# A change to a kernel

A Trainium2 kernel in Tile for eight cores. Each change is traced through the code before it is run; then its result is given, and at the end why.

## The inputs

From the reference program:

~~~python
kernel_name = 'mk_adj_ffn_d2_adj_r2_eb4aef'
~~~

The reference program's inputs, by name, type and shape, before any split over the cores:

~~~text
x: bfloat16 [8192, 128]
adj: bfloat16 [8192, 8192]
L0_gnn_W: bfloat16 [128, 128]
L0_ffn_gate_w: bfloat16 [128, 8]
L0_ffn_gate_b: bfloat16 [8]
L0_ffn_W1: bfloat16 [8, 128, 256]
L0_ffn_b1: bfloat16 [8, 256]
L0_ffn_W2: bfloat16 [8, 256, 128]
L0_ffn_b2: bfloat16 [8, 128]
L1_gnn_weight: bfloat16 [256, 128]
L1_gnn_bias: bfloat16 [128]
L1_ffn_Wg: bfloat16 [128, 8]
L1_ffn_bg: bfloat16 [8]
L1_ffn_W1: bfloat16 [8, 128, 256]
L1_ffn_b1: bfloat16 [8, 256]
L1_ffn_W2: bfloat16 [8, 256, 128]
L1_ffn_b2: bfloat16 [8, 128]
~~~

## The kernel

This version passes the check below.

~~~python
import concourse.bass as bass
import concourse.tile as tile
from concourse import mybir
BF = mybir.dt.bfloat16
F32 = mybir.dt.float32
ALU = mybir.AluOpType
ACTF = mybir.ActivationFunctionType
ET = mybir.EngineType
AXX = mybir.AxisListType.X
GROUPS = [list(range(8))]
P = 128
NT = 8
NR = 8
EPS = 1e-5
AB = 24
STAGES = [(t, 0, 4) for t in range(6)] + [(6, 0, 2), (6, 2, 2), (7, 0, 2), (7, 2, 2)]
def input_shard_spec():
    return {"adj": (("core_a", "core_b", "hbm"), None)}
def kernel(tc, ins, outs):
    nc = tc.nc
    x, adj, out = ins["x"], ins["adj"], outs[0]
    PE, DVE, ACT, POOL = nc.tensor, nc.vector, nc.scalar, nc.gpsimd
    with (
        tc.sbuf_pool(name="const", bufs=1) as cp,
        tc.sbuf_pool(name="keep", bufs=1) as kp,
        tc.psum_pool(name="acc", bufs=1) as accp,
        tc.psum_pool(name="ph", bufs=3) as php,
        tc.psum_pool(name="py", bufs=2) as pyp,
        tc.psum_pool(name="misc", bufs=1) as mp,
        tc.sbuf_pool(name="small", bufs=2) as sp,
        tc.manual_schedule(engines={ET.PE, ET.DVE, ET.Activation, ET.Pool, ET.SP}),
    ):
        adjT = kp.tile([P, NT, 32, P], F32, name="adjT")
        adjv = adjT[:].bitcast(BF).rearrange("p t b (m q) -> p t b m q", q=2)
        xown = kp.tile([P, NT, P], BF, name="xown")
        xcur = kp.tile([P, NT, P], F32, name="xcur")
        xs = kp.tile([P, NR, NT, P], BF, name="xs")
        yall = xs
        ymine = kp.tile([P, NT, P], BF, name="ymine")
        dis = kp.tile([P, NT], F32, name="dis")
        oall = adjT[:, 0, :, :].bitcast(BF).rearrange("p b m -> p (b m)").rearrange(
            "p (r i d) -> p r i d", r=NR, i=NT)
        omine = ymine
        r0 = nc.sync.partition_id() * 1024
        nc.sync.dma_start(out=xown[:].rearrange("p (g q) d -> p g (q d)", q=2),
                          in_=x[bass.ds(r0, 1024), :].rearrange("(g p q) d -> p g (q d)", p=P, q=2))
        idf = cp.tile([P, P], F32, name="idf")
        idb = cp.tile([P, P], BF, name="idb")
        POOL.memset(idf[:], 0.0)
        POOL.affine_select(out=idf[:], in_=idf[:], compare_op=ALU.not_equal, fill=1.0,
                           base=0, pattern=[[-1, P]], channel_multiplier=1)
        mhalf = cp.tile([P, 8], F32, name="mhalf")
        POOL.memset(mhalf[:], -0.5)
        onec = cp.tile([P, 1], BF, name="onec")
        DVE.memset(onec[:], 1.0)
        ones1 = cp.tile([1, P], BF, name="ones1")
        DVE.memset(ones1[:], 1.0)
        def rstd(dst, var):
            n = var.shape[1]
            POOL.tensor_scalar(dst, var, EPS, None, ALU.add)
            POOL.tensor_tensor(dst, dst, mhalf[:, 0:n], ALU.pow)
        def ln_tile(mv, i, src):
            bn_one(mv, i, src)()
        def bn_one(mv, i, src):
            st = sp.tile([P, 6], F32, name="bnst", bufs=4)
            DVE.bn_stats(st[:], src)
            return lambda: DVE.bn_aggr(mv[:, i, :], st[:])
        def ln_pair(mv, i, srcs):
            for f in [bn_one(mv, i + n, srcs[n]) for n in range(2)]:
                f()
            rstd(mv[:, i:i + 2, 1], mv[:, i:i + 2, 1])
        w0T = cp.tile([P, P], BF, name="w0T")
        w1g = cp.tile([P, 2, P], BF, name="w1g")
        biasg = cp.tile([1, P], BF, name="biasg")
        W1_0 = cp.tile([P, 8, 256], BF, name="W1_0")
        W2_0 = cp.tile([P, 8, 256], BF, name="W2_0")
        wv = xs[:, :, 0:4, :].rearrange("p g j d -> p g (j d)")
        W1 = [W1_0[:], wv[:, :, 0:256]]
        W2 = [W2_0[:], wv[:, :, 256:512]]
        GW = [cp.tile([P, 8], F32, name=f"GW_{l}") for l in range(2)]
        GB = [cp.tile([P, 8], F32, name=f"GB_{l}") for l in range(2)]
        B1 = [cp.tile([P, 16], F32, name=f"B1_{l}") for l in range(2)]
        B2 = [cp.tile([8, P], BF, name=f"B2_{l}") for l in range(2)]
        zrow = cp.tile([1, 512], BF, name="zrow")
        names = [("L0_ffn_gate_w", "L0_ffn_gate_b", "L0_ffn_W1", "L0_ffn_b1", "L0_ffn_W2", "L0_ffn_b2"),
                 ("L1_ffn_Wg", "L1_ffn_bg", "L1_ffn_W1", "L1_ffn_b1", "L1_ffn_W2", "L1_ffn_b2")]
        raww = cp.tile([P, P], BF, name="raww")
        rawg = [cp.tile([P, 8], BF, name=f"rawg{l}") for l in range(2)]
        rawgb = [cp.tile([1, 8], BF, name=f"rawgb{l}") for l in range(2)]
        rawb = [cp.tile([16, P], BF, name=f"rawb{l}") for l in range(2)]
        dn = cp.tile([P, NT], F32, name="dn")
        cwd = nc.dram_tensor("cw_rows", [2, 2, 8, 512], BF)
        def small_loads():
            yield raww[:], ins["L0_gnn_W"][:, :]
            yield w1g[:], ins["L1_gnn_weight"].rearrange("(t p) f -> p t f", p=P)
            yield biasg[:], ins["L1_gnn_bias"].rearrange("(o f) -> o f", o=1)
            for l in range(2):
                g, gb, a, b, c, d = names[l]
                yield rawg[l][:], ins[g][:, :]
                yield rawgb[l][:], ins[gb].rearrange("(o f) -> o f", o=1)
                yield rawb[l][:], ins[b].rearrange("e (t p) -> (e t) p", p=P)
                yield B2[l][:], ins[d][:, :]
        smalls = small_loads()
        def load_small(n):
            for _ in range(n):
                nxt = next(smalls, None)
                if nxt is not None:
                    nc.sync.dma_start(out=nxt[0], in_=nxt[1])
        def prep_small():
            pw = php.tile([P, P], BF, name="pw", tag="ph")
            PE.transpose(pw[:, 0:P], raww[:], idb[:])
            ACT.copy(w0T[:], pw[:, 0:P])
            yield
            for l in range(2):
                POOL.tensor_copy(GW[l][:], rawg[l][:])
                pg = php.tile([P, 8], F32, name="pg", tag="ph")
                PE.matmul(pg[:], lhsT=ones1[:], rhs=rawgb[l][:], start=True, stop=True)
                ACT.copy(GB[l][:], pg[:])
                yield
                pb = php.tile([P, 16], BF, name="pb", tag="ph")
                PE.transpose(pb[:, 0:16], rawb[l][:], idb[0:16, 0:16])
                ACT.copy(B1[l][:], pb[:, 0:16])
                yield
        def load_weights(l, q):
            q.dma_start(out=W1[l], in_=ins[names[l][2]].rearrange("e d h -> d e h"))
            for t in range(2):
                q.dma_start(out=W2[l][:, :, t * P:(t + 1) * P],
                                  in_=ins[names[l][4]].rearrange("e (t p) d -> t p e d", p=P)[t])
        acc = accp.tile([P, 2, 512], F32, name="acc0", tag="acc")
        with (
            tc.sbuf_pool(name="stage", bufs=4) as stp,
            tc.sbuf_pool(name="pha", bufs=1) as pa,
        ):
            junk = pa.tile([P, 2, AB * 32], BF, name="junk")
            dstat = pa.tile([P, 3, P], F32, name="dstat")
            rsA = pa.tile([P, NT, 4], F32, name="rsA")
            adjr = adj.rearrange("(t u m) (a j) -> t u a m j", u=4, m=32, a=4)
            stages = {}
            def load(t):
                for u in range(4):
                    st = stp.tile([P, 2048], BF, name="st")
                    nc.sync.dma_start(out=st[:], in_=adjr[t, u])
                    stages[t, u] = st
            def flip(t, u):
                st = stages.pop((t, u))
                DVE.transpose(adjT[:, t, :, 32 * u:32 * u + 32],
                              st[:].bitcast(F32).rearrange("p (r b k) -> p b r k", r=2, k=16))
                ACT.activation(junk[:], st[:].rearrange("p (r f) -> p r f", r=2)[:, :, 0:AB * 32],
                               ACTF.Copy, accum_out=rsA[:, t, u:u + 1])
            def slots(s):
                t, u0, nu = STAGES[s]
                return [(4 * t + u, q, xs[:, 4 * (t % 2) + u, 2 * (t // 2) + q, :])
                        for u in range(u0, u0 + nu) for q in range(2)]
            fill = []
            def drain(cols, least=0):
                least = cols - least
                while fill and cols > 0:
                    n, f = fill.pop(0)
                    f()
                    cols -= n
                if cols > least:
                    pw = php.tile([P, 512], F32, name="pwarm", tag="ph")
                while cols > least:
                    PE.matmul(pw[:], lhsT=idb[:], rhs=adjv[:, 0, 0:4, :, 0], start=True, stop=True)
                    cols -= 512
            def old_new(s):
                t, u0, nu = STAGES[s]
                c0, w = 32 * u0, 32 * nu
                def piece(b, q, xsl):
                    def f():
                        PE.matmul(acc[:, t // 4, (t % 4) * P + c0:(t % 4) * P + c0 + w], lhsT=xsl,
                                  rhs=adjv[:, t, b, c0:c0 + w, q], start=False, stop=False)
                    return f
                for j in sorted(scaled):
                    for sl in slots(j):
                        fill.append((w, piece(*sl)))
            scaled, summed = set(), set()
            def new_k(s):
                t, u0, nu = STAGES[max(summed)]
                end = 32 * (u0 + nu)
                full = t + 1 if end == P else t
                def piece(n, b, q, xsl, last):
                    def f():
                        for h in range(2):
                            a, z = 4 * h, min(4 * h + 4, full)
                            if z > a:
                                PE.matmul(acc[:, h, 0:(z - a) * P], lhsT=xsl, rhs=adjv[:, a:z, b, :, q],
                                          start=False, stop=last)
                        if full == t:
                            o = (t % 4) * P
                            PE.matmul(acc[:, t // 4, o:o + end], lhsT=xsl, rhs=adjv[:, t, b, 0:end, q],
                                      start=False, stop=False)
                    return f
                sl = slots(s)
                for n, (b, q, xsl) in enumerate(sl):
                    fill.append((full * P + (end if full == t else 0),
                                 piece(n, b, q, xsl, s == len(STAGES) - 1 and n == len(sl) - 1)))
                scaled.add(s)
            ccm = tc.collective(replica_groups=GROUPS, shared_outs=[dstat[:], xs[:]], sems=len(STAGES) + 1)
            cc = ccm.__enter__()
            sems = cc.sems
            load(0)
            load(1)
            DVE.memset(zrow[:], 0.0)
            for h in range(2):
                PE.matmul(acc[:, h, :], lhsT=zrow[:, 0:P], rhs=zrow[:], start=True, stop=False)
            warm = sp.tile([P, 1], F32, name="warm")
            ACT.activation(warm[:], mhalf[:, 0:1], ACTF.Gelu)
            mv0 = sp.tile([P, NT, 2], F32, name="mv0")
            for h in range(2):
                for f in [bn_one(mv0, i, xown[:, i, :]) for i in range(4 * h, 4 * h + 4)]:
                    f()
                rstd(mv0[:, 4 * h:4 * h + 4, 1], mv0[:, 4 * h:4 * h + 4, 1])
            flip(0, 0)
            for i in range(NT):
                DVE.tensor_scalar(ymine[:, i, :], xown[:, i, :], mv0[:, i, 0:1], mv0[:, i, 1:2],
                                  ALU.subtract, ALU.mult)
            incx = cc.remote_dma_broadcast_einops(xs[:], ymine[:], remote_sem=sems[-1],
                                                  repeat="R (g k) t d -> S (R k) g t d", sizes={"g": 8})
            flip(0, 1)
            selw = cp.tile([P, 32], F32, name="selw")
            DVE.tensor_reduce(selw[:], idf[:].rearrange("p (a m) -> p m a", a=4), AXX, ALU.add)
            gsel = cp.tile([P, 8], F32, name="gsel")
            DVE.tensor_reduce(gsel[:].rearrange("p (u q) -> p u q", q=2),
                              idf[:].rearrange("p (u k q) -> p u q k", u=4, q=2), AXX, ALU.add)
            ksel = cp.tile([P, 16], F32, name="ksel")
            DVE.tensor_reduce(ksel[:], idf[:].rearrange("p (u k q) -> p k u q", u=4, q=2),
                              mybir.AxisListType.XY, ALU.add)
            DVE.tensor_copy(idb[:], idf[:])
            pds, pscs, rows, cols = {}, {}, {}, {}
            def ev_sum(s):
                t, u0, nu = STAGES[s]
                a, z = 32 * u0, 32 * (u0 + nu)
                pd = pds[s] = php.tile([P, 1], F32, name="pd", tag="ph")
                for b in range(AB, 32):
                    for q in range(2):
                        PE.matmul(pd[a:z], lhsT=adjv[:, t, b, a:z, q], rhs=onec[:],
                                  start=(b == AB and q == 0), stop=False)
                for u in range(u0, u0 + nu):
                    PE.matmul(pd[32 * u:32 * u + 32], lhsT=selw[:], rhs=rsA[:, t, u:u + 1],
                              start=False, stop=True, tile_position=(0, 32 * u))
                old_new(s)
                summed.add(s)
            def ev_deg(s):
                t, u0, nu = STAGES[s]
                a, z = 32 * u0, 32 * (u0 + nu)
                deg = sp.tile([P, 1], F32, name="deg")
                DVE.tensor_copy(deg[a:z], pds[s][a:z])
                POOL.tensor_tensor(dn[a:z, t:t + 1], deg[a:z], mhalf[a:z, 0:1], ALU.pow)
            def ev_psc(s):
                t, u0, nu = STAGES[s]
                a, z = 32 * u0, 32 * (u0 + nu)
                dk = sp.tile([P, 16], F32, name="dk")
                DVE.tensor_scalar(dk[a:z], ksel[a:z], dn[a:z, t:t + 1], None, ALU.mult)
                psc = pscs[s] = pyp.tile([8, 16], F32, name="psc", tag="py")
                PE.matmul(psc[0:2 * nu], lhsT=gsel[a:z, 2 * u0:2 * u0 + 2 * nu], rhs=dk[a:z], start=True, stop=True)
            def ev_row(s):
                t, u0, nu = STAGES[s]
                row = sp.tile([8, 16], F32, name="row")
                ACT.copy(row[0:2 * nu], pscs[s][0:2 * nu])
                dt = dstat[32 * (s % 4):32 * (s % 4) + 2 * nu, s // 4, :]
                inc = cc.remote_dma_broadcast_einops(dt, row[0:2 * nu], remote_sem=sems[s], repeat="R g k -> S g (R k)")
                if s == 0:
                    cc.wait_inc(sems[-1], incx, acquire=[xs[:]])
                cc.wait_inc(sems[s], inc, acquire=[dt])
            def ev_pcol(s):
                t, u0, nu = STAGES[s]
                pcol = cols[s] = mp.tile([P, 8], F32, name="pcol", tag="misc")
                p0, n = 32 * (s % 4), 2 * nu
                PE.transpose(pcol[:, 0:n], dstat[p0:p0 + n, s // 4, :], idf[p0:p0 + n, p0:p0 + n])
            def ev_scale(s):
                n = 2 * STAGES[s][2]
                col = sp.tile([P, 8], F32, name="col")
                DVE.tensor_copy(col[:, 0:n], cols[s][:, 0:n])
                for n, (b, q, xsl) in enumerate(slots(s)):
                    eng = POOL if s < 6 and n >= 5 else DVE
                    eng.tensor_scalar(xsl, xsl, col[:, n:n + 1], None, ALU.mult)
                new_k(s)
            def ev_dis(t):
                h0 = 64 * (t % 2)
                pdis = pyp.tile([P, 2], F32, name="pdis", tag="py")
                for q in range(2):
                    PE.matmul(pdis[h0:h0 + 64, q:q + 1],
                              lhsT=idf[:].rearrange("p (k q) -> p q k", q=2)[:, q, :], rhs=dn[:, t:t + 1],
                              start=True, stop=True)
                ACT.copy(dis[h0:h0 + 64, 2 * (t // 2):2 * (t // 2) + 2], pdis[h0:h0 + 64, :])
            prep = prep_small()
            order = [(t, u) for t in range(NT) for u in range(4)]
            end = {s: 4 * t + u0 + nu - 1 for s, (t, u0, nu) in enumerate(STAGES)}
            LS = len(STAGES) - 1
            for n, (t, u) in enumerate(order):
                if u == 0:
                    if t + 2 < NT:
                        load(t + 2)
                    if t:
                        load_small(3)
                if n >= 2:
                    flip(t, u)
                for s in range(LS + 1):
                    when = (0, 0, 1, 1, 2, 2) if s >= 6 else (0, 0, 1, 1, 3, 3)
                    for f, d in zip((ev_sum, ev_deg, ev_psc, ev_row, ev_pcol, ev_scale), when):
                        if n == end[s] + d and not (s == LS and f is not ev_sum):
                            f(s)
                if u == 3 and t >= 1:
                    ev_dis(t - 1)
                if n >= 21:
                    next(prep, None)
                drain(2900 if n >= 16 else 2000, 1200 if n >= 12 else 0)
            s = LS
            ev_deg(s)
            drain(1500)
            ev_psc(s)
            ev_row(s)
            ev_dis(NT - 1)
            load_weights(0, nc.scalar)
            drain(4500)
            ev_pcol(s)
            drain(10 ** 9)
            ev_scale(s)
            drain(10 ** 9)
            ccm.__exit__(None, None, None)
        with (
            tc.sbuf_pool(name="hid", bufs=8) as hp,
            tc.sbuf_pool(name="cwb", bufs=4) as cbp,
            tc.sbuf_pool(name="work", bufs=2) as wk,
        ):
            class Half:
                pass
            def unpermute(half, a):
                aggT = wk.tile([P, 512], BF, name="aggT")
                ACT.copy(aggT[:].rearrange("d (g q p) -> d g q p", g=2, q=2),
                         a[:, half, :].rearrange("d (g p q) -> d g q p", g=2, q=2))
                return aggT
            def norm_in(half, upd, mix=()):
                S = Half()
                S.half, S.h, S.cb = half, {}, {}
                mv = sp.tile([P, 4, 2], F32, name="mv")
                mix = list(mix)
                def other(n):
                    for f in mix[:n]:
                        f()
                    del mix[:n]
                for i in (0, 2):
                    upd(i)
                    upd(i + 1)
                    ln_pair(mv, i, [xcur[:, half * 4 + i + n, :] for n in range(2)])
                    other(3)
                S.xf = []
                for i in range(4):
                    xf = wk.tile([P, P], F32, name="xf", bufs=4)
                    DVE.tensor_scalar(xf[:], xcur[:, half * 4 + i, :], mv[:, i, 0:1], mv[:, i, 1:2],
                                      ALU.subtract, ALU.mult)
                    S.xf.append(xf)
                    other(2)
                other(100)
                return S
            def norm_T(S):
                pt = php.tile([P, 4, P], F32, name="ptn", tag="ph")
                for i in range(4):
                    PE.transpose(pt[:, i, :], S.xf[i][:], idf[:])
                S.xb = wk.tile([P, 512], BF, name="xnT")
                S.xf4 = wk.tile([P, 4, P], F32, name="xfT", bufs=1)
                DVE.tensor_copy(S.xb[:], pt[:].rearrange("p a b -> p (a b)"))
                ACT.copy(S.xf4[:], pt[:])
            def bc(ap):
                return ap.unsqueeze(2).broadcast_to([P, 4, 8])
            def logits(l, S):
                S.pl = mp.tile([P, 4, 8], F32, name="pl", tag="misc")
                for i in range(4):
                    PE.matmul(S.pl[:, i, :], lhsT=S.xf4[:, i, :], rhs=GW[l][:], start=True, stop=True)
            def route(l, S):
                lg = sp.tile([P, 4, 8], F32, name="lg")
                top = sp.tile([P, 4, 8], F32, name="top")
                cw = sp.tile([P, 4, 8], F32, name="cw")
                out = [lambda: DVE.tensor_tensor(lg[:], S.pl[:], GB[l][:].unsqueeze(1).broadcast_to([P, 4, 8]), ALU.add)]
                def tops():
                    for i in range(4):
                        DVE.max(top[:, i, :], lg[:, i, :])
                out.append(tops)
                if l == 0:
                    sh = sp.tile([P, 4, 8], F32, name="sh")
                    th = sp.tile([P, 4, 8], F32, name="th")
                    ex = sp.tile([P, 4, 8], F32, name="ex")
                    m = sp.tile([P, 4, 8], F32, name="m")
                    ssum = sp.tile([P, 4], F32, name="ssum")
                    rsum = sp.tile([P, 4], F32, name="rsum")
                    def a1():
                        DVE.tensor_tensor(sh[:], lg[:], bc(top[:, :, 0]), ALU.subtract)
                        ACT.activation(th[:], sh[:], ACTF.Tanh, scale=0.5)
                    out += [
                        a1,
                        lambda: DVE.tensor_tensor(m[:], lg[:], bc(top[:, :, 1]), ALU.is_ge),
                        lambda: DVE.tensor_scalar(sh[:], th[:], -1.0, 1.0, ALU.mult, ALU.add),
                        lambda: DVE.reciprocal(sh[:], sh[:]),
                        lambda: DVE.scalar_tensor_tensor(ex[:], th[:], 1.0, sh[:], ALU.add, ALU.mult),
                        lambda: DVE.tensor_reduce(ssum[:], ex[:], AXX, ALU.add),
                        lambda: DVE.tensor_tensor(m[:], m[:], ex[:], ALU.mult),
                        lambda: DVE.reciprocal(rsum[:], ssum[:]),
                        lambda: DVE.tensor_tensor(cw[:], m[:], bc(rsum[:]), ALU.mult),
                    ]
                else:
                    out.append(lambda: DVE.tensor_tensor(cw[:], lg[:], bc(top[:, :, 1]), ALU.is_ge))
                def rows():
                    pc = mp.tile([8, 512], F32, name="pc", tag="misc")
                    for i in range(4):
                        PE.transpose(pc[:, i * P:(i + 1) * P], cw[:, i, :], idf[:])
                    S.cwT = sp.tile([8, 512], BF, name="cwT")
                    DVE.tensor_copy(S.cwT[:], pc[:])
                    dr = cwd[l, S.half]
                    nc.sync.dma_start(out=dr, in_=S.cwT[:])
                    if S.half == 0:
                        for e in range(0, 8, 2):
                            fetch(l, S, e)
                out.append(rows)
                return out
            def fetch(l, S, e):
                t = cbp.tile([P, 2, 512], BF, name="cb")
                nc.sync.dma_start(out=t[:], in_=cwd[l, S.half][e:e + 2, :].unsqueeze(0).broadcast_to([P, 2, 512]))
                S.cb[e], S.cb[e + 1] = t[:, 0, :], t[:, 1, :]
            def mm1(l, S, u):
                e, hh = u // 2, u % 2
                if hh == 0:
                    S.h[e] = hp.tile([P, 2, 512], BF, name="hT")
                ph = php.tile([P, 512], F32, name="ph", tag="ph")
                PE.matmul(ph[:], lhsT=W1[l][:, e, hh * P:(hh + 1) * P], rhs=S.xb[:], start=True, stop=True)
                ACT.activation(S.h[e][:, hh, :], ph[:], ACTF.Gelu, bias=B1[l][:, u:u + 1])
            def mm2(l, S, e, done):
                h = S.h[e]
                DVE.tensor_tensor(h[:], h[:], S.cb[e].unsqueeze(1).broadcast_to([P, 2, 512]), ALU.mult)
                if e == 0:
                    S.py = pyp.tile([P, 4, P], F32, name="py", tag="py")
                    PE.matmul(S.py[:].rearrange("p a b -> p (a b)"), lhsT=zrow[:, 0:P], rhs=zrow[:], start=True, stop=False)
                    for i in range(4):
                        PE.matmul(S.py[:, i, :], lhsT=S.cwT[:, i * P:(i + 1) * P], rhs=B2[l][:], start=False, stop=False)
                for i in range(4):
                    for hh in range(2):
                        PE.matmul(S.py[:, i, :], lhsT=h[:, hh, i * P:(i + 1) * P],
                                  rhs=W2[l][:, e, hh * P:(hh + 1) * P], start=False, stop=(e == 7 and i == 3 and hh == 1))
                if e == 7:
                    done(S)
            def layer(l, S0, S1, hooks, lag, done):
                pend = []
                for u in range(32):
                    hf = u // 16
                    S = (S0, S1)[hf]
                    mm1(l, S, u % 16)
                    for f in hooks.get(u, ()):
                        f()
                    if u % 2:
                        pend.append((max(u + lag[hf], hf * 16), S, (u % 16) // 2))
                    if pend and pend[0][0] <= u:
                        _, Sx, e = pend.pop(0)
                        mm2(l, Sx, e, done)
                        if Sx is S0 and e % 2:
                            fetch(l, S1, e - 1)
                for _, Sx, e in pend:
                    mm2(l, Sx, e, done)
            ccm = tc.collective(replica_groups=GROUPS, shared_outs=[xs[:]], sems=2)
            cc = ccm.__enter__()
            sems = cc.sems
            def upd0(half, po):
                def f(i):
                    ii = half * 4 + i
                    DVE.scalar_tensor_tensor(xcur[:, ii, :], po[:, i, :], dis[:, ii:ii + 1], xown[:, ii, :],
                                             ALU.mult, ALU.add)
                return f
            pos = []
            for half in range(2):
                aggT = unpermute(half, acc)
                po = pyp.tile([P, 4, P], F32, name="po", tag="py")
                for i in range(4):
                    PE.matmul(po[:, i, :], lhsT=aggT[:, i * P:(i + 1) * P], rhs=w0T[:], start=True, stop=True)
                pos.append(po)
            S0 = norm_in(0, upd0(0, pos[0]))
            norm_T(S0)
            logits(0, S0)
            S1 = Half()
            def done0(S):
                half = S.half
                xh = xcur[:, 4 * half:4 * half + 4, :]
                DVE.tensor_tensor(xh, S.py[:], xh, ALU.add)
                mv = sp.tile([P, 4, 2], F32, name="mvy")
                for i in (0, 2):
                    ln_pair(mv, i, [xcur[:, half * 4 + i + n, :] for n in range(2)])
                for i in range(4):
                    ii = half * 4 + i
                    DVE.tensor_scalar(ymine[:, ii, :], xcur[:, ii, :], mv[:, i, 0:1], mv[:, i, 1:2],
                                      ALU.subtract, ALU.mult)
                yv = yall[:, :, half * 4:half * 4 + 4, :]
                inc = cc.remote_dma_broadcast_einops(yv, ymine[:, half * 4:half * 4 + 4, :], sizes={"g": 8},
                                                     remote_sem=sems[half], repeat="R (g k) i d -> S (R k) g i d")
                cc.wait_inc(sems[half], inc, acquire=[yv])
            def run(fs):
                for f in fs:
                    f()
            layer(0, S0, S1, {
                0: [lambda: S1.__dict__.update(norm_in(1, upd0(1, pos[1]), route(0, S0)).__dict__)],
                6: [lambda: norm_T(S1)],
                7: [lambda: logits(0, S1)],
                8: [lambda: run(route(0, S1))],
            }, (12, 1), done0)
            ccm.__exit__(None, None, None)
            y1T = []
            acc1 = accp.tile([P, 2, 512], F32, name="acc1", tag="acc")
            def gnn1(kh, h):
                for g in range(8):
                    for j in range(4 * kh, 4 * kh + 4):
                        PE.matmul(acc1[:, h, :], lhsT=yall[:, g, j, :],
                                  rhs=adjv[:, 4 * h:4 * h + 4, 8 * (j // 2) + g, :, j % 2],
                                  start=(kh == 0 and g == 0 and j == 0),
                                  stop=(kh == 1 and g == 7 and j == 7))
                        yield
            for _ in gnn1(0, 0):
                pass
            for half in range(2):
                pt = mp.tile([P, 512], BF, name="pty", tag="misc")
                for i in range(4):
                    PE.transpose(pt[:, i * P:(i + 1) * P], ymine[:, half * 4 + i, :], idb[:])
                yTk = kp.tile([P, 512], BF, name=f"yTk{half}")
                ACT.copy(yTk[:], pt[:])
                y1T.append(yTk)
            for _ in gnn1(0, 1):
                pass
            load_weights(1, nc.sync)
            for _ in gnn1(1, 0):
                pass
            ccm = tc.collective(replica_groups=GROUPS, shared_outs=[adjT[:, 0, :, :]], sems=2)
            cc = ccm.__enter__()
            sems = cc.sems
            ov = out.rearrange("(r g p q) d -> g p r (q d)", r=NR, g=4, q=2)
            def project(half):
                aggT = unpermute(half, acc1)
                po = pyp.tile([P, 4, P], F32, name="po", tag="py")
                for i in range(4):
                    PE.matmul(po[:, i, :], lhsT=y1T[half][:, i * P:(i + 1) * P], rhs=w1g[:, 0, :], start=True, stop=False)
                    PE.matmul(po[:, i, :], lhsT=ones1[:], rhs=biasg[:], start=False, stop=False)
                    PE.matmul(po[:, i, :], lhsT=aggT[:, i * P:(i + 1) * P], rhs=w1g[:, 1, :], start=False, stop=True)
                def f(i):
                    ii = half * 4 + i
                    DVE.scalar_tensor_tensor(xcur[:, ii, :], po[:, i, :], 0.0, xcur[:, ii, :], ALU.max, ALU.add)
                return norm_in(half, f)
            rest = gnn1(1, 1)
            def some(n):
                for _ in range(n):
                    next(rest, None)
            some(3)
            T0 = project(0)
            some(15)
            norm_T(T0)
            some(2)
            logits(1, T0)
            some(2)
            def done1(S):
                half = S.half
                om = omine[:, half * 4:half * 4 + 4, :]
                DVE.tensor_tensor(om, S.py[:], xcur[:, half * 4:half * 4 + 4, :], ALU.add)
                o = oall[:, :, half * 4:half * 4 + 4, :]
                inc = cc.remote_dma_broadcast_einops(o, om, remote_sem=sems[half], repeat="R p i d -> S p R i d")
                cc.wait_inc(sems[half], inc, acquire=[o])
                for c in range(2 * half, 2 * half + 2):
                    nc.sync.dma_start(out=ov[c], in_=oall[:, :, 2 * c:2 * c + 2, :].rearrange("p r q d -> p r (q d)"))
            T1 = Half()
            hooks = {u: [lambda: some(2)] for u in range(0, 7)}
            hooks[0].append(lambda: run(route(1, T0)))
            hooks[7] = [lambda: T1.__dict__.update(project(1).__dict__)]
            hooks[11] = [lambda: norm_T(T1)]
            hooks[12] = [lambda: logits(1, T1)]
            hooks[13] = [lambda: run(route(1, T1))]
            layer(1, T0, T1, hooks, (10, 1), done1)
            ccm.__exit__(None, None, None)
~~~

## The check

Each version is built for the chip and then run in the instruction-level simulator with its race detector on. The run must end, and the outputs must be finite and agree with the reference within bounds. A version can fail by a data race, a semaphore race, a deadlock, NaN or inf, wrong values, a read of memory that it has not written, or a refusal by the build. The simulator fills memory that was never written with NaN and refuses most reads of bytes that still belong to an earlier tile. Tile gives a tile its slot at its first write; tiles of one tag take their slots in the order in which the code first writes them, while other ready work may be reordered; a deadlock over slots is found when the kernel is built. The race detector takes semaphore waits and drains, with what follows from them, as order. Queue order serves between TensorE's matmuls and transposes, except in the row-tile case below; on another engine it does not order a compute instruction's write after an earlier compute instruction's read, whatever the distance. It also counts as data races, when nothing orders them, two engines on one PSUM bank and 32-partition quadrant, reads included; two matmuls from different row tiles of one tiling mode into one bank and quadrant; and two Pool instructions in which different Q7 cores both read or both write the same 16 partitions, the cores being counted from each operand's start partition. A wait on an engine's compute instruction covers its earlier compute instructions. Most reads of SBUF or PSUM bytes last written under another tensor's name are refused, padding included.

## Change 1, to the kernel above

~~~diff
--- before.py
+++ after.py
@@ -320,7 +320,7 @@
             drain(10 ** 9)
             ccm.__exit__(None, None, None)
         with (
-            tc.sbuf_pool(name="hid", bufs=8) as hp,
+            tc.sbuf_pool(name="hid", bufs=11) as hp,
             tc.sbuf_pool(name="cwb", bufs=4) as cbp,
             tc.sbuf_pool(name="work", bufs=2) as wk,
         ):
@@ -371,7 +371,7 @@
             def route(l, S):
                 lg = sp.tile([P, 4, 8], F32, name="lg")
                 top = sp.tile([P, 4, 8], F32, name="top")
-                cw = sp.tile([P, 4, 8], F32, name="cw")
+                cw = S.cw = sp.tile([P, 4, 8], F32, name="cw")
                 out = [lambda: DVE.tensor_tensor(lg[:], S.pl[:], GB[l][:].unsqueeze(1).broadcast_to([P, 4, 8]), ALU.add)]
                 def tops():
                     for i in range(4):
@@ -400,19 +400,18 @@
                     ]
                 else:
                     out.append(lambda: DVE.tensor_tensor(cw[:], lg[:], bc(top[:, :, 1]), ALU.is_ge))
-                def rows():
-                    pc = mp.tile([8, 512], F32, name="pc", tag="misc")
-                    for i in range(4):
-                        PE.transpose(pc[:, i * P:(i + 1) * P], cw[:, i, :], idf[:])
-                    S.cwT = sp.tile([8, 512], BF, name="cwT")
-                    DVE.tensor_copy(S.cwT[:], pc[:])
-                    dr = cwd[l, S.half]
-                    nc.sync.dma_start(out=dr, in_=S.cwT[:])
-                    if S.half == 0:
-                        for e in range(0, 8, 2):
-                            fetch(l, S, e)
-                out.append(rows)
                 return out
+            def rows(l, S):
+                pc = mp.tile([8, 512], F32, name="pc", tag="misc")
+                for i in range(4):
+                    PE.transpose(pc[:, i * P:(i + 1) * P], S.cw[:, i, :], idf[:])
+                S.cwT = sp.tile([8, 512], BF, name="cwT")
+                DVE.tensor_copy(S.cwT[:], pc[:])
+                dr = cwd[l, S.half]
+                nc.sync.dma_start(out=dr, in_=S.cwT[:])
+                if S.half == 0:
+                    for e in range(0, 8, 2):
+                        fetch(l, S, e)
             def fetch(l, S, e):
                 t = cbp.tile([P, 2, 512], BF, name="cb")
                 nc.sync.dma_start(out=t[:], in_=cwd[l, S.half][e:e + 2, :].unsqueeze(0).broadcast_to([P, 2, 512]))
@@ -438,23 +437,27 @@
                                   rhs=W2[l][:, e, hh * P:(hh + 1) * P], start=False, stop=(e == 7 and i == 3 and hh == 1))
                 if e == 7:
                     done(S)
-            def layer(l, S0, S1, hooks, lag, done):
+            def layer(l, S0, S1, hooks, start, done):
                 pend = []
                 for u in range(32):
-                    hf = u // 16
-                    S = (S0, S1)[hf]
+                    S = (S0, S1)[u // 16]
                     mm1(l, S, u % 16)
                     for f in hooks.get(u, ()):
                         f()
                     if u % 2:
-                        pend.append((max(u + lag[hf], hf * 16), S, (u % 16) // 2))
+                        pend.append((max(u + 1, start), S, (u % 16) // 2))
                     if pend and pend[0][0] <= u:
-                        _, Sx, e = pend.pop(0)
-                        mm2(l, Sx, e, done)
-                        if Sx is S0 and e % 2:
-                            fetch(l, S1, e - 1)
-                for _, Sx, e in pend:
-                    mm2(l, Sx, e, done)
+                        second(l, S1, done, *pend.pop(0)[1:])
+                for _, S, e in pend:
+                    second(l, S1, done, S, e)
+            def second(l, S1, done, S, e):
+                mm2(l, S, e, done)
+                if S is not S1 and e % 2:
+                    fetch(l, S1, e - 1)
+            def keep_warm(n):
+                pw = php.tile([P, 512], F32, name="pwarm", tag="ph")
+                for _ in range(n):
+                    PE.matmul(pw[:], lhsT=idb[:], rhs=adjv[:, 4:8, 0, :, 0], start=True, stop=True)
             ccm = tc.collective(replica_groups=GROUPS, shared_outs=[xs[:]], sems=2)
             cc = ccm.__enter__()
             sems = cc.sems
@@ -471,10 +474,13 @@
                 for i in range(4):
                     PE.matmul(po[:, i, :], lhsT=aggT[:, i * P:(i + 1) * P], rhs=w0T[:], start=True, stop=True)
                 pos.append(po)
+            keep_warm(8)
             S0 = norm_in(0, upd0(0, pos[0]))
             norm_T(S0)
-            logits(0, S0)
             S1 = Half()
+            def mid0():
+                logits(0, S0)
+                S1.__dict__.update(norm_in(1, upd0(1, pos[1]), route(0, S0)).__dict__)
             def done0(S):
                 half = S.half
                 xh = xcur[:, 4 * half:4 * half + 4, :]
@@ -494,11 +500,12 @@
                 for f in fs:
                     f()
             layer(0, S0, S1, {
-                0: [lambda: S1.__dict__.update(norm_in(1, upd0(1, pos[1]), route(0, S0)).__dict__)],
-                6: [lambda: norm_T(S1)],
-                7: [lambda: logits(0, S1)],
-                8: [lambda: run(route(0, S1))],
-            }, (12, 1), done0)
+                1: [mid0],
+                10: [lambda: rows(0, S0)],
+                12: [lambda: norm_T(S1)],
+                14: [lambda: logits(0, S1), lambda: run(route(0, S1))],
+                23: [lambda: rows(0, S1)],
+            }, 20, done0)
             ccm.__exit__(None, None, None)
             y1T = []
             acc1 = accp.tile([P, 2, 512], F32, name="acc1", tag="acc")
@@ -516,8 +523,8 @@
                 pt = mp.tile([P, 512], BF, name="pty", tag="misc")
                 for i in range(4):
                     PE.transpose(pt[:, i * P:(i + 1) * P], ymine[:, half * 4 + i, :], idb[:])
-                yTk = kp.tile([P, 512], BF, name=f"yTk{half}")
-                ACT.copy(yTk[:], pt[:])
+                yTk = xown[:, 4 * half:4 * half + 4, :].rearrange("p i d -> p (i d)")
+                ACT.copy(yTk, pt[:])
                 y1T.append(yTk)
             for _ in gnn1(0, 1):
                 pass
@@ -545,11 +552,9 @@
                     next(rest, None)
             some(3)
             T0 = project(0)
-            some(15)
+            some(16)
             norm_T(T0)
-            some(2)
-            logits(1, T0)
-            some(2)
+            T1 = Half()
             def done1(S):
                 half = S.half
                 om = omine[:, half * 4:half * 4 + 4, :]
@@ -559,12 +564,15 @@
                 cc.wait_inc(sems[half], inc, acquire=[o])
                 for c in range(2 * half, 2 * half + 2):
                     nc.sync.dma_start(out=ov[c], in_=oall[:, :, 2 * c:2 * c + 2, :].rearrange("p r q d -> p r (q d)"))
-            T1 = Half()
+            def mid1():
+                logits(1, T0)
+                run(route(1, T0))
             hooks = {u: [lambda: some(2)] for u in range(0, 7)}
-            hooks[0].append(lambda: run(route(1, T0)))
+            hooks[1].append(mid1)
             hooks[7] = [lambda: T1.__dict__.update(project(1).__dict__)]
-            hooks[11] = [lambda: norm_T(T1)]
-            hooks[12] = [lambda: logits(1, T1)]
-            hooks[13] = [lambda: run(route(1, T1))]
-            layer(1, T0, T1, hooks, (10, 1), done1)
+            hooks[8] = [lambda: rows(1, T0)]
+            hooks[14] = [lambda: norm_T(T1)]
+            hooks[17] = [lambda: logits(1, T1), lambda: run(route(1, T1))]
+            hooks[23] = [lambda: rows(1, T1)]
+            layer(1, T0, T1, hooks, 18, done1)
             ccm.__exit__(None, None, None)
~~~

### Trace

1. The hunks in order.
 - `hid` goes from 8 to 11 buffers of 2048 B per partition.
 - `cw` is also stored as `S.cw`.
 - `rows` leaves `route` and becomes `rows(l, S)`: PSUM tag `misc`, tile `cwT`, a write of `cwd[l, S.half]`, and four fetches when half is 0.
 - `layer` takes one `start` in place of `lag`. `second` does `mm2` and the fetch for the second half. `keep_warm` writes a `ph` tile.
 - `keep_warm(8)` is called after the two `po` groups, and `mid0` takes `logits(0, S0)` and `norm_in(1, ...)`.
 - Layer 0 gets new hook numbers and `start` 20.
 - `yTk` becomes a view of `xown`, replacing two 1 KiB `keep` tiles.
 - `some(15)`, `some(2)`, `some(2)` become `some(16)`, and `logits(1, T0)` moves into `mid1`.
 - Layer 1 gets new hook numbers and `start` 18.

2. Does SBUF still fit?
 - `keep`: 131072 + 2048 + 4096 + 16384 + 2048 + 32 = 155680.
 - `const`, padded to 32 B: 13248.
 - `small`: bnst 128, warm 64, mv0 128, deg 64, dk 128, row 128, col 64, mv 64, lg/top/cw 768, sh/th/ex/m 1024, ssum/rsum 128, cwT 2048, mvy 64, giving 4800.
 - Second phase: `hid` 11 × 2048 = 22528, `cwb` 8192, `work` 2048 × 4 = 8192, giving 38912.
 - The sum is 212640 B. The Trainium skill's SBUF page gives about 208 KiB usable on trn2, which is 212992 B. So it fits narrowly. The first phase needs only about 21 KB beside the shared pools.

3. Can the `hT` slots deadlock? In layer 0 half 0 takes eight tiles at u = 0, 2, ..., 14, and half 1 takes tiles 9, 10, 11 at u = 16, 18, 20. Tile 12 at u = 22 needs slot 0, whose last reader is `mm2` of e = 0. The first pend entry is `(max(2, 20), S0, 0)`, popped at u = 20, before u = 22. Tile 13 at u = 24 needs e = 1, popped at u = 21; tile 14 at u = 26 needs e = 2, popped at u = 22. Layer 1 starts at 18 and releases sooner. No cycle arises.

4. When do `cwT` and `cb` of the first half exist? `10: [lambda: rows(0, S0)]` writes `cwd[0, 0]` and then issues fetches e = 0, 2, 4, 6 into four `cb` slots. The first `mm2` is at u = 20, so it finds them. In layer 1, `hooks[8]` runs `rows(1, T0)`, ahead of u = 18. `S.cw` is written by the last `route` function before either call, and with two `cw` slots S0 and S1 do not displace each other.

5. When does the second half get its `cb`? `second` contains `if S is not S1 and e % 2: fetch(l, S1, e - 1)`, and `fetch` reads `cwd[l, S.half][e:e + 2, :]`. The only writer of those rows is `nc.sync.dma_start(out=dr, in_=S.cwT[:])` inside `rows`, now at `23: [lambda: rows(0, S1)]`. The layer 0 trips by hand:
 - u = 20: pops S0 e = 0, which is even, so no fetch.
 - u = 21: pops S0 e = 1, so `fetch(0, S1, 0)` reads `cwd[0, 1][0:2]`.
 - u = 22: pops e = 2, no fetch.
 - u = 23: the hook runs first and writes `cwd[0, 1]`; then e = 3 is popped and `fetch(0, S1, 2)` follows the write.

 The fetch at u = 21 is therefore emitted two trips before the only write of its rows.

6. Could something else have filled those rows, or could the fetch be served late? `cwd` is made by `nc.dram_tensor("cw_rows", [2, 2, 8, 512], BF)`, and a search for its uses gives only `rows` and `fetch`. Layer 0 half 1 has index `[0, 1]`, which the `[0, 0]` write at u = 10 does not touch. SP is among the manually scheduled engines, and both DMAs are `nc.sync` instructions. A dependency taken from code order would hold the later write behind the earlier read, not the reverse. The fetch is thus a read of DRAM that nothing wrote, on every run. In the old code `rows` for S1 ran inside the hook at u = 8, while the first fetch for S1 came at u = 15 (lag 12, e = 0 at u = 13, e = 1 at u = 14 or later), so the write preceded it.

7. Step 5 applied to layer 1, `start` 18: e = 0 at u = 18, e = 1 at u = 19 with `fetch(1, T1, 0)`, e = 3 at u = 21 with `fetch(1, T1, 2)`. `hooks[23]` writes `cwd[1, 1]` afterwards, so two of the four pairs are read unwritten there. In step 6 the old e = 1 pop is exactly u = 14, since one entry is popped per trip from u = 13; its conclusion stands.

8. Where does the bad data go? In layer 0 `S1.cb[0]` and `S1.cb[1]` hold the fetched bytes. At u = 28 `mm2` multiplies `h` by `S.cb[0]`, and the product enters the `S.py` accumulation, then `xcur` and the broadcast `ymine`. NaN fill from the simulator would spread to every core. The unwritten read itself comes first.

9. The remaining places.
 - `yTk` over `xown`: the last reads of `xown` are the `upd0(1, ...)` calls in `mid0`, long before `ACT.copy(yTk, pt[:])`. The written name and the matmul's later read share the tensor `xown`, and the BF copy from a BF PSUM transpose is a read legal on ScalarE.
 - `keep_warm`: `idb` and `adjv[:, 4:8, 0, :, 0]` are written in the first phase. The output is [P, 512] F32, one bank, with start and stop set, and nothing reads it.
 - `misc` has one buffer: `pl` S0 at u = 1, `pc` at 10, `pl` S1 at 14, `pc` at 23, each consumed by DVE code emitted before the next.
 - `xfT` has one buffer: `logits(0, S0)` at u = 1 precedes `norm_T(S1)` at u = 12; in layer 1, u = 1 precedes u = 14.
 - `gnn1(1, 1)` has 32 matmuls: 3 + 16 + 7 × 2 = 33 steps, so it ends by u = 6, before `project(1)` at u = 7.

10. Weighing. Space, slots and the moved tiles close. The fetch for the second half at u = 21 against the write at u = 23 is certain on every schedule that keeps code order, and layer 1 repeats it. The expected first failure is a read of `cwd` rows that were never written. NaN in the outputs is the later form of the same fault, and the report might name it that way. A data race is less likely, since a tracked dependency orders the pair in the wrong direction.

Verdict before the run: it reads memory that it has not written, or goes out of bounds (chance of passing: 3 in 100).

### Result

The version produced NaN or inf.

~~~text
concourse.bass_interp.WorkerFailure: Worker process crashed during simulation: 1 (exit code 1), 2 (exit code 1), 3 (exit code 1), 4 (exit code 1), 5 (exit code 1), 6 (exit code 1), 7 (exit code 1), 8 (exit code 1)
Worker 1 raised bass_rust.NonfiniteError: cw_rows has 131072 nan elements, 100%
(The other workers' errors are in this exception's `raised`, and on stderr.)
~~~

## Trying a fix

Step 5 found this fault, and step 7 its copy in layer 1. `cw_rows` is the DRAM tensor `cwd`, and 131072 is 128 × 2 × 512, one broadcast `fetch`, so the 100% NaN read matches `fetch(0, S1, 0)` at u = 21. Both `rows` hooks must precede their layer's first second-half fetch.

~~~diff
--- before.py
+++ after.py
@@ -505,5 +505,5 @@
                 12: [lambda: norm_T(S1)],
                 14: [lambda: logits(0, S1), lambda: run(route(0, S1))],
-                23: [lambda: rows(0, S1)],
+                21: [lambda: rows(0, S1)],
             }, 20, done0)
             ccm.__exit__(None, None, None)
@@ -574,5 +574,5 @@
             hooks[14] = [lambda: norm_T(T1)]
             hooks[17] = [lambda: logits(1, T1), lambda: run(route(1, T1))]
-            hooks[23] = [lambda: rows(1, T1)]
+            hooks[19] = [lambda: rows(1, T1)]
             layer(1, T0, T1, hooks, 18, done1)
             ccm.__exit__(None, None, None)
~~~

Hooks run before `second` in a trip, so the writes at u = 21 and u = 19 precede the first fetches in those trips. `route` has run at 14 and 17, so `S.cw` exists. The `misc` order stays `pl`, `pc`, `pl`, `pc`, and the two `cwT` slots suffice. Space is unchanged and the build has already passed. The remaining risk is a race hidden behind the NaN, for instance around `yTk` over `xown`, though its dependencies are tracked. Chance of passing: 90 in 100.

The patched version passed the check.

The run confirms that both hook moves together remove the fault, and no race showed. It tested neither hunk alone, and the patched version was not run on a chip. The patch cures the fault: each `rows` write is now emitted ahead of its layer's first second-half fetch. It gives up part of the delay the change put between `route` and `rows`: nine trips become seven in layer 0, six become two in layer 1.

## Why change 1 failed

A fetch from DRAM gets the right rows only if their write is emitted before it, since a dependency taken from code order cannot hold a read for a later write. In `layer` two things set that order: `hooks` places the write, while `start` and the `pend` pops place the reads. In layer 0 change 1 put the write at u = 23 and the first read at u = 21.

In the original kernel `rows` ran inside `run(route(0, S1))` at u = 8, and the first fetch for S1 came at u = 15.

A chip would be harmed too, by the code itself: `mm2` multiplies `h` by whatever DRAM held, so the routing weights used there are stale bytes (not run).

The trace in hindsight. Steps 5 and 6 decided it. Step 7 is false where it says "the old e = 1 pop is exactly u = 14": that entry's threshold is 3 + 12 = 15, so it was popped at u = 15. Step 10's expected first failure, a read of `cwd` rows that were never written, is what the run stopped on; the result is called NaN because the simulator fills unwritten memory with NaN. NaN in the outputs, its later form, was not reached, and no race was reported. The layer 1 repeat in step 7 was not reached either; the patched version moves both hooks, so no run shows that repeat by itself.

To carry over. When a change moves a write to a later unrolled trip, list the trip of every read that needs what it writes, including reads placed by another number such as `start`, and check that each is emitted after the write.
